# A change to a kernel

A Trainium2 kernel in raw Bass. Each change is traced through the code before it is run; then its result is given, and at the end why.

## The inputs

From the reference program:

~~~python
kernel_name = 'mk_xattn_ffn_d4_seqx_r4_a17d77'
~~~

The reference program's inputs, by name, type and shape:

~~~text
x: float32 [8, 256, 256]
ctx_1024: float32 [8, 77, 256]
fside_SxS2_0: float32 [256, 77]
L0_xattn_Wq: float32 [16, 256, 16]
L0_xattn_bq: float32 [16, 16]
L0_xattn_Wk: float32 [16, 256, 16]
L0_xattn_bk: float32 [16, 16]
L0_xattn_Wv: float32 [16, 256, 16]
L0_xattn_bv: float32 [16, 16]
L0_xattn_Wo: float32 [256, 256]
L0_xattn_bo: float32 [256]
L0_ffn_w1: float32 [1024, 256]
L0_ffn_conv_w: float32 [1024, 1, 3]
L0_ffn_conv_b: float32 [1024]
L0_ffn_w2: float32 [256, 1024]
L1_xattn_Wq: float32 [256, 256]
L1_xattn_Wk: float32 [256, 256]
L1_xattn_Wv: float32 [256, 256]
L1_xattn_Wp: float32 [256, 256]
L1_xattn_bp: float32 [256]
L1_xattn_ln_g: float32 [16]
L1_xattn_ln_b: float32 [16]
L1_ffn_in_proj_w: float32 [768, 256]
L1_ffn_in_proj_b: float32 [768]
L1_ffn_out_w: float32 [256, 256]
L1_ffn_out_b: float32 [256]
L1_ffn_gate_w: float32 [8, 256]
L1_ffn_gate_b: float32 [8]
L1_ffn_w1: float32 [8, 1024, 256]
L1_ffn_b1: float32 [8, 1024]
L1_ffn_w2: float32 [8, 256, 1024]
L1_ffn_b2: float32 [8, 256]
L1_ffn_ln1_g: float32 [256]
L1_ffn_ln1_b: float32 [256]
L1_ffn_ln2_g: float32 [256]
L1_ffn_ln2_b: float32 [256]
L2_xattn_Wq: float32 [256, 256]
L2_xattn_Wkv: float32 [256, 512]
L2_xattn_Wo: float32 [256, 256]
L2_xattn_rel_bias: float32 [32, 16]
L2_ffn_signatures_raw: float32 [64, 256]
L2_ffn_knot_values: float32 [8]
L2_ffn_temperature: float32 [1]
L2_ffn_compress_w1: float32 [256, 64]
L2_ffn_compress_b1: float32 [64]
L2_ffn_compress_w2: float32 [64, 2]
L2_ffn_compress_b2: float32 [2]
L2_ffn_spline_w1: float32 [64, 2, 16]
L2_ffn_spline_b1: float32 [64, 16]
L2_ffn_spline_w2: float32 [64, 16, 1]
L2_ffn_spline_b2: float32 [64, 1]
L2_ffn_directions: float32 [64, 256]
L2_ffn_norm_gamma: float32 [256]
L2_ffn_norm_beta: float32 [256]
L2_ffn_output_scale: float32 [1]
L3_ffn_weight: float32 [256, 256]
~~~

## The kernel

This version passes the check below. Parts that the changes do not touch are left out, as marked.

~~~python
# ... lines 1 to 3 stand in the diff
from concourse import mybir
F32 = mybir.dt.float32
BF16 = mybir.dt.bfloat16
U32 = mybir.dt.uint32
ALU = mybir.AluOpType
ACT = mybir.ActivationFunctionType
AX = mybir.AxisListType
P = 128
B = 8
S = 256
T = S // P
NT = B * T
D = 256
C = D // P
S2 = 77
H = 16
DH = D // H
# ... lines 21 to 23 left out
FC = FF // P
E = 8
G = 128
NTILES = 64
NCL = 8
TPC = NTILES // NCL
GRID = 16
COMP = 64
KNOTS = 8
BUCKETS = 32
NREL = S + S2 - 1
TABLE = 3 * GRID + GRID + 1 + D
EPS = 1e-5
ROUND = 1.5 * 2.0 ** 23
NORMS = ("ffn0", "norm2", "spline", "ctx3", "ffn3")
STAGES = ("att0", "ffn0", "att1", "qkv", "samp", "moe", "norm2", "att2", "route", "gates", "tail")
def relative_bucket(rel):
    half = BUCKETS // 2
# ... lines 42 to 51 left out
PACK1 = dict(before=P, in_w=C * 3 * D, in_b=3 * D, out_w=C * D, out_b=D, gate_w=C * E, gate_b=E, eb1=E * FC, eb2=D,
             ln1g=D, ln1b=D, ln2g=D, ln2b=D, onehot=NREL, rel=H)
PACK2 = dict(wq2=C * D, wk2=C * D, wv2=C * D, wo2=C * D,
             sig=D, knots=KNOTS, temp=1, oscale=1, cw1=C * COMP, cb1=1, cw2=2, cb2=2, table=TABLE,
             ng=D, nb=D, had=C * D, w3=C * D)
# ... lines 57 to 62 left out
        self.eng, self.sem, self.base, self.reg, self.per, self.n = eng, sem, 0, None, 0, 0
    def begin(self, reg, per):
        self.reg, self.per, self.n = reg, per, 0
# ... lines 66 to 69 left out
    def inc(self, ins):
        ins.then_inc(self.sem, 1)
        self.n += 1
        if self.reg is None:
            self.base += 1
            self.n = 0
    def sync(self):
        value = self.base + self.n
        if self.reg is not None:
            value = self.reg * self.per + value
        self.eng.wait_ge(self.sem, value)
    def link(self, ins):
        self.inc(ins)
        self.sync()
def program(nc, pack0, pack1, pack2, x_in, ctx_in, ctxT_in, w1T_in, w2T_in, ew1_in, ew2_in, out):
    with ExitStack() as ctx:
        def sb(name, shape, dt=F32):
            return ctx.enter_context(nc.sbuf_tensor(name, shape, dt))
        def sem(name):
            return ctx.enter_context(nc.semaphore(name))
        def sems(stage, *names):
            return {"stage": stage, **{n: sem(f"{stage}_{n}") for n in names}}
        X = sb("X", [P, NT, D])
        CTX = sb("CTX", [S2, B, D])
        CTXT = sb("CTXT", [P, C, B, S2])
        W0 = sb("W0", [P, N0])
        W1 = sb("W1", [P, N1])
# ... lines 97 to 99 left out
        identb = sb("identb", [P, P], BF16)
        neghalf = sb("neghalf", [P, NT * H])
        PS = ctx.enter_context(nc.psum_tensor("PS", [P, 8, 512], F32))
        assert N2 + KEEP0 <= N0, (N2 + KEEP0, N0)
        w = {}
        for tensor, pack, at in ((W0, PACK0, 0), (W1, PACK1, 0), (W0, PACK2, KEEP0)):
# ... lines 106 to 108 left out
        ident, ones, blk, iota = w["ident"], w["ones"], w["blk"], w["iota"]
        def kc(name, n):
            return w[name].rearrange("p (c n) -> p c n", c=C)
        def bank(b, n=512, at=0, parts=P):
            return PS[0:parts, b, at:at + n]
        class Cut:
            def __init__(self, tensor, at=0, end=None):
                self.t, self.at, self.end = tensor, at, end
            def __call__(self, n, parts=P, dt=F32):
                words = n if dt != BF16 else n // 2
                v = self.t[0:parts, self.at:self.at + words]
                self.at += words
                assert self.end is None or self.at <= self.end, (self.at, self.end)
                assert self.at <= self.t.shape[1], self.at
                return v.bitcast(BF16) if dt == BF16 else v
        small = sb("small", [P, 1024])
        csmall = Cut(small)
        stats = csmall(T * 6).rearrange("p (t s) -> p t s", t=T)
# ... lines 127 to 139 left out
        var_ready, rstd_ready, z_ready = (sem(n) for n in ("var_ready", "rstd_ready", "z_ready"))
        def nth(s, i):
            return i + B * NORMS.index(s["stage"])
        def ln_dve(ch, v, i, s, z, src=None):
# ... lines 144 to 172 left out
        CHUNKS = [min(P * c, HS - P) for c in range(NCH)]
# ... lines 174 to 184 left out
        QROWS = 32
# ... lines 186 to 210 left out
        cut = Cut(big, C * FF + FC * D, F_END)
# ... lines 212 to 274 left out
        def att_dve(v, ch, lay):
            s = at_
            def stats_of(j):
                b = j % 2
                if j >= 2:
                    v.wait_ge(s["z_ready"], SAMPLE(lay, j) - 1)
                for t in range(T):
                    ch.inc(v.bn_stats(a_stats[b][:, t, :], X[:, T * j + t, :]))
                ch.sync()
                for t in range(T):
                    ch.inc(v.bn_aggr(a_mv[b][:, t, :], a_stats[b][:, t, :]))
                ch.sync()
                v.tensor_scalar(a_ve[b], a_mv[b][:, :, 1], EPS, None, ALU.add).then_inc(s["var_ready"], 1)
# ... lines 288 to 319 left out
            def normed(u):
                o3 = bank(6 + u % 2, H * (DH + 1)).rearrange("p (h d) -> p h d", h=H)
                v.wait_ge(s["o_full"], PTILE(lay, u) + 1)
                if u:
                    v.wait_ge(s["on_ready"], PTILE(lay, u))
                ch.link(v.reciprocal(a_rec, o3[:, :, DH]))
                v.tensor_tensor(a_O.rearrange("p (h d) -> p h d", h=H), o3[:, :, 0:DH],
                                a_rec.unsqueeze(2).broadcast_to([P, H, DH]), ALU.mult).then_inc(s["on_ready"], 1)
# ... lines 328 to 332 left out
            def centered():
                v.wait_ge(in_ffn, 48)
                for name, wsum in zip(("wk1", "wq1"), a_wsum):
                    w3 = w[name].rearrange("p (g d) -> p g d", d=DH)
# ... lines 337 to 356 left out
            def keys_kept():
                for n in range(4):
                    m, half = n // 2, n % 2
                    v.wait_ge(s["k_psum"], 4 * lay + n + 1)
                    for w2 in range(2):
                        dst = a_KB[lay][:, m, w2, 4 * half:4 * half + 4, :].rearrange("p b s -> p (b s)")
                        src = bank(n, 4 * S2)
# ... lines 364 to 392 left out
            for u in range(NT + 1):
                i, odd = divmod(u, 2)
                if u >= 1:
                    normed(u - 1)
                if lay == 1 and odd and i + 2 < B:
                    head_normed(i + 2)
                if lay == 1 and not odd and i + 2 < B:
                    query_vars(i + 2)
                if u + 2 < NT:
                    scores(u + 2)
                if u >= 1:
# ... lines 404 to 409 stand in the diff
                        z_of(j)
                    else:
                        stats_of(j)
        def key_vars(v, ch, n):
            s = at_
            v.wait_ge(s["ksq_ready"], n + 1)
            ch.link(v.tensor_reduce(a_kvar[:, n * 2 * H:(n + 1) * 2 * H],
                                    a_ksq[:, n * 2 * D:(n + 1) * 2 * D].rearrange("p (g d) -> p g d", d=DH), AX.X, ALU.add))
# ... lines 418 to 429 left out
        def att_pool(g, lay):
# ... lines 431 to 434 left out
            def biased(j):
                bias = w["bo0" if lay == 0 else "bp1"].unsqueeze(1).broadcast_to([P, T, D])
                g.wait_ge(s["z_ready"], SAMPLE(lay, j) + 1)
                xs = X[:, T * j:T * j + T, :]
                g.tensor_tensor(xs, xs, bias, ALU.add).then_inc(s["xb_ready"], 1)
            def rstd_of(j):
                g.wait_ge(s["var_ready"], SAMPLE(lay, j) + 1)
                g.tensor_tensor(a_rstd[j % 2], a_ve[j % 2], neghalf[:, 0:T], ALU.pow).then_inc(s["rstd_ready"], 1)
# ... lines 443 to 490 left out
        def att_act(a, lay):
            s = at_
            scale = {0: DH ** -0.5, 1: 1.0, 2: 1.0}[lay]
            def taken(*key):
                a.wait_ge(s["ring_full"], ring[(lay,) + key] + 1)
            def extra(kind, j):
# ... lines 497 to 500 left out
                elif kind == "kt":
                    for m in range(C):
                        for w2 in range(2):
                            ins = a.activation(a_KB[lay][:, m, w2, j, :], bank(b, S2, m * S2), ACT.Identity,
                                               bias=a_bpar[:, w2:w2 + 1], scale=a_gpar[:, w2:w2 + 1])
# ... lines 506 to 672 left out
            def turned(u):
                pe.wait_ge(s["on_ready"], PTILE(lay, u) + 1)
                for c in range(C):
                    ins = pe.transpose(bank(6 + u % 2, P, c * P), a_O[:, c * P:(c + 1) * P], ident)
                ins.then_inc(s["ot_full"], 1)
# ... lines 678 to 724 left out
        cut = Cut(big)
# ... lines 726 to 731 left out
        cut = Cut(scr)
# ... lines 733 to 755 left out
        ffn0 = sems("ffn0", "wsum_ready", "wsum_psum", "taps_ready", "w_ready", "wide1_ready", "zT_psum", "zT_ready", "h_psum", "g_ready", "y_psum", "silu_ready", "amax_ready", "amaxT_psum",
                    "wide2_ready", "row2_psum", "row2_ready", "scaled_ready", "aq_ready", "o_psum", "o_kept")
        def ternary(ch, v, src, dst, inv):
            ch.link(v.tensor_scalar(src, src, inv, ROUND, ALU.mult, ALU.add))
            ch.link(v.tensor_scalar(src, src, ROUND, 1.0, ALU.subtract, ALU.min))
            ch.link(v.tensor_scalar(dst, src, -1.0, None, ALU.max))
# ... lines 762 to 764 left out
            def stats_of(i):
                b = i % 2
                for t in range(T):
                    ch.inc(v.bn_stats(f_stats[b][:, t, :], X[:, T * i + t, :]))
                ch.sync()
                for t in range(T):
                    ch.inc(v.bn_aggr(f_mv[b][:, t, :], f_stats[b][:, t, :]))
                ch.sync()
                v.tensor_scalar(f_ve[b], f_mv[b][:, :, 1], EPS, None, ALU.add).then_inc(var_ready, 1)
# ... lines 774 to 785 left out
                v.tensor_copy(f_wide1, f_deq.unsqueeze(2).broadcast_to([P, T, P])).then_inc(s["wide1_ready"], 1)
# ... lines 787 to 802 left out
                v.tensor_tensor(f_amax, f_top[:, 0, :], f_top[:, 1, :], ALU.max).then_inc(s["amax_ready"], 1)
# ... lines 804 to 842 left out
            v.sem_inc(s["w_ready"], 1)
# ... lines 844 to 865 left out
            def rstd_of(i):
                g.wait_ge(var_ready, i + 1)
                g.tensor_tensor(f_rstd[i % 2], f_ve[i % 2], neghalf[:, 0:T], ALU.pow).then_inc(rstd_ready, 1)
# ... lines 869 to 899 left out
            def normed(i):
                a.wait_ge(s["zT_psum"], i + 1)
                if i:
                    a.wait_ge(s["g_ready"], PAIRS * i)
                a.activation(f_row1, bank(4, S, S), ACT.Copy)
                a.activation(f_zT, bank(4).bitcast(BF16)[:, 0:C * S].rearrange("p (c s) -> p c s", c=C),
                             ACT.Copy).then_inc(s["zT_ready"], 1)
# ... lines 907 to 1024 left out
        cut = Cut(big)
# ... lines 1026 to 1029 left out
        cut = Cut(scr, FF * C + FC * D)
# ... lines 1031 to 1035 left out
        two = lambda view: [view() for _ in range(2)]
        cut = Cut(scr)
# ... lines 1038 to 1060 left out
        SLOT = sb("SLOT", [P, NT * 2], U32)
        SHARE = sb("SHARE", [P, NT, 2])
# ... lines 1063 to 1076 left out
        cut = Cut(scr, 8192)
# ... lines 1078 to 1087 left out
        qkv = sems("qkv", "var_ready", "rstd_ready", "z_ready", "zT_psum", "zT_ready", "qkv_psum", "q_evac", "v_evac", "z_kept", "bias_psum", "bias_ready")
# ... lines 1089 to 1097 left out
        def tiles(i, t=0, n=1):
# ... lines 1099 to 1117 left out
            v.tensor_scalar(q_rstd, q_mv[:, :, 1], EPS, None, ALU.add).then_inc(s["var_ready"], 1)
# ... lines 1119 to 1141 left out
            g.tensor_tensor(q_rstd, q_rstd, neghalf[:, 0:NT], ALU.pow).then_inc(s["rstd_ready"], 1)
# ... lines 1143 to 1150 left out
            a.sem_inc(s["zT_ready"], 2)
# ... lines 1152 to 1172 left out
            pe.sem_inc(s["zT_psum"], 2)
# ... lines 1174 to 1275 left out
                v.tensor_scalar(s_ve[u % 2], s_mv[u % 2][:, 1:2], EPS, None, ALU.add).then_inc(s["var_ready"], 1)
# ... lines 1277 to 1280 left out
            def normed(u):
                v.wait_ge(s["rstd_ready"], u + 1)
                v.wait_ge(s["y_taken"], turns(TAKES, u + 1))
                v.scalar_tensor_tensor(out=m_X1[:, tile_of(u), :], in0=s_yg[u % 2], scalar=s_rstd[u % 2], in1=w["ln1b"],
                                       op0=ALU.mult, op1=ALU.add).then_inc(s["x1_ready"], 1)
# ... lines 1286 to 1406 left out
            def rstd_of(u):
                g.wait_ge(s["var_ready"], u + 1)
                g.tensor_tensor(s_rstd[u % 2], s_ve[u % 2], neghalf[:, 0:1], ALU.pow).then_inc(s["rstd_ready"], 1)
# ... lines 1410 to 1485 left out
            def turned(u):
                pe.wait_ge(s["x1_ready"], u + 1)
                if u:
                    pe.wait_ge(s["xT_ready"], u)
                for c in range(C):
                    ins = pe.transpose(bank(7, P, c * P), m_X1[:, tile_of(u), c * P:(c + 1) * P], ident)
                ins.then_inc(s["xT_psum"], 1)
# ... lines 1493 to 1725 left out
            def rstd_of(i):
                g.wait_ge(var_ready, nth(s, i) + 1)
                g.tensor_tensor(n_rstd[i % 2], n_ve[i % 2], neghalf[:, 0:T], ALU.pow).then_inc(rstd_ready, 1)
# ... lines 1729 to 1771 left out
        cut = Cut(big)
        r_Z = cut(NT * D).rearrange("p (n d) -> p n d", n=NT)
        g_v, g_low, g_val, g_dif = (cut(NT * NCL) for _ in range(4))
        g_in, g_at = (cut(NT * NCL * (KNOTS - 1)).rearrange("p (n k) -> p n k", k=KNOTS - 1) for _ in range(2))
        r_OH = cut(NT * NTILES).rearrange("p (n c l) -> p n c l", n=NT, c=NCL)
        r_pick = cut(NT * NTILES)
        r_comp = cut(NT * 2).rearrange("p (n j) -> p n j", n=NT)
# ... lines 1779 to 1781 left out
        cut = Cut(scr)
# ... lines 1783 to 1791 left out
        r_h = [cut(S, parts=COMP) for _ in range(2)]
# ... lines 1793 to 1797 left out
        def route_dve(v, ch):
# ... lines 1799 to 1811 left out
            def stats_of(i):
                for t in range(T):
                    ch.inc(v.bn_stats(r_stats[i % 2][:, t, :], X[:, T * i + t, :]))
                ch.sync()
                for t in range(T):
                    ch.inc(v.bn_aggr(r_mv[i % 2][:, t, :], r_stats[i % 2][:, t, :]))
                ch.sync()
                v.tensor_scalar(r_ve[i % 2], r_mv[i % 2][:, :, 1], EPS, None, ALU.add).then_inc(s["var_ready"], 1)
            stats_of(0)
            stats_of(1)
            for i in range(B):
                v.wait_ge(s["rstd_ready"], i + 1)
# ... lines 1824 to 1832 left out
            v.tensor_tensor(r_comp, bank(3, NT * 2).rearrange("p (n j) -> p n j", n=NT), cb2, ALU.add).then_inc(s["cp_ready"], 1)
        def route_pool(g):
            s = route
            for i in range(B):
                g.wait_ge(s["var_ready"], i + 1)
                g.tensor_tensor(r_rstd[i % 2], r_ve[i % 2], neghalf[:, 0:T], ALU.pow).then_inc(s["rstd_ready"], 1)
        def route_act(a):
            s = route
            for i in range(B):
                a.wait_ge(s["zT_psum"], i + 1)
                a.activation(r_zT[i % 2], bank(0).rearrange("p (c n) -> p c n", c=C), ACT.Copy).then_inc(s["zT_ready"], 1)
                a.wait_ge(s["h_psum"], i + 1)
                a.activation(r_h[i % 2], bank(1 + i % 2, S, 0, COMP), ACT.Gelu, bias=w["cb1"][0:COMP, :]).then_inc(s["h_ready"], 1)
            a.wait_ge(s["cp_ready"], 1)
            a.activation(r_comp, r_comp, ACT.Tanh)
        def route_pe(pe):
            s = route
            cw1 = kc("cw1", COMP)
            pe.wait_ge(s["sig_ready"], 1)
            for c in range(C):
                ins = pe.transpose(bank(0, NTILES, c * NTILES), r_q[:, c * P:(c + 1) * P], ident[0:NTILES, 0:NTILES])
            ins.then_inc(s["sig_psum"], 1)
            pe.wait_ge(s["sigT_ready"], 1)
# ... lines 1856 to 1862 stand in the diff
                if i:
                    pe.wait_ge(s["zT_ready"], i)
                for t in range(T):
                    for c in range(C):
                        ins = pe.transpose(bank(0, P, c * S + t * P), r_Z[:, T * i + t, c * P:(c + 1) * P], ident)
                ins.then_inc(s["zT_psum"], 1)
                if i:
                    compressed(i - 1)
                pe.wait_ge(s["zT_ready"], i + 1)
                for k in range(C):
                    ins = pe.matmul(bank(1 + i % 2, S, 0, COMP), cw1[:, k, :], r_zT[i % 2][:, k, :], start=(k == 0), stop=(k == C - 1))
                ins.then_inc(s["h_psum"], 1)
# ... lines 1875 to 1880 left out
        def gates_dve(v, ch):
# ... lines 1882 to 1888 left out
            def calibrated(scores, turn):
                args = g_v.rearrange("p (b t c) -> p b t c", b=4, t=4) if turn == 0 else g_v.rearrange("p (n c) -> p n c", n=NT)
                v.tensor_scalar(args, scores, r_temp, -87.0, ALU.mult, ALU.max).then_inc(s["arg_ready"], 1)
                v.wait_ge(s["exp_ready"], turn + 1)
# ... lines 1893 to 1923 left out
            ch.link(v.tensor_reduce(r_sel, pick.rearrange("p n c l -> p n l c"), AX.X, ALU.add))
            first_max(calibrated(r_sel, 1), r_ohl)
            ch.link(v.tensor_tensor(r_OH, r_ohc.unsqueeze(3).broadcast_to([P, NT, NCL, TPC]),
                                    r_ohl.unsqueeze(2).broadcast_to([P, NT, NCL, TPC]), ALU.mult))
        def gates_pool(g):
            pass
        def gates_act(a):
            s = gates
# ... lines 1932 to 1949 stand in the diff
        f3_z = cut(T * D).rearrange("p (t d) -> p t d", t=T)
        f3_zT = cut(C * S).rearrange("p (c s) -> p c s", c=C)
# ... lines 1952 to 2221 stand in the diff
                sp.dma_start(out[i, :, :].rearrange("(t p) d -> p t d", p=P),
                             X[:, T * i:T * i + T, :]).then_inc(out_stored, 16)
            sp.wait_ge(out_stored, 16 * B)
        block = ctx.enter_context(nc.Block())
        @block.sync
        def _(sp):
            sp.dma_start(CTXT[:, :, :, :], ctxT_in.rearrange("(c p) b s -> p c b s", p=P)).then_inc(in_ctx, 16)
# ... lines 2229 to 2234 left out
            sp.dma_start(W1[:, :], pack1).then_inc(in_w2, 16)
# ... lines 2236 to 2241 left out
            sp.dma_start(CTX[:, :, :], ctx_in.rearrange("b s d -> s b d")).then_inc(in_ctx, 16)
# ... lines 2243 to 2380 left out
        ident=np.eye(P, dtype=np.float32), ones=np.ones((P, P), np.float32),
# ... lines 2382 to 2392 left out
        before=np.triu(np.ones((P, P), np.float32), 1),
        in_w=_rows(a["L1_ffn_in_proj_w"].T), in_b=_row(a["L1_ffn_in_proj_b"]),
        out_w=_rows(a["L1_ffn_out_w"].T), out_b=_row(a["L1_ffn_out_b"]),
# ... lines 2396 to 2408 left out
        oscale=_all(a["L2_ffn_output_scale"]), cw1=_rows(a["L2_ffn_compress_w1"]),
        cb1=_pad(a["L2_ffn_compress_b1"][:, None]), cw2=_pad(a["L2_ffn_compress_w2"]), cb2=_all(a["L2_ffn_compress_b2"]),
        table=np.concatenate([spline, spline], 0), ng=_all(a["L2_ffn_norm_gamma"]), nb=_all(a["L2_ffn_norm_beta"]),
# ... lines 2412 to 2420 left out
    for name, array in arrays.items():
        sent[name] = np.ascontiguousarray(array)
        args.append(nc.dram_tensor(name, array.shape, F32, kind="ExternalInput").ap())
# ... lines 2424 to 2427 left out
~~~

## The check

Each version is built for the chip and then run in the instruction-level simulator with its race detector on. The run must end, and the outputs must be finite and agree with the reference within bounds. A version can fail by a data race, a semaphore race, a deadlock, NaN or inf, wrong values, a read of memory that it has not written, or a refusal by the build. The simulator fills memory that was never written with NaN and refuses most reads of bytes that still belong to an earlier tile.

## Change 1, to the kernel above

~~~diff
--- before.py
+++ after.py
@@ -1,3 +1,4 @@
+import itertools
 from contextlib import ExitStack
 import numpy as np
 import concourse.bass as bass
@@ -404,6 +405,8 @@
                     residual(u - 1)
                 if lay == 0 and u == 5:
                     centered()
+                if lay == 2 and u in (12, 13):
+                    last_weights_dve(v, ch, u - 12)
                 j = i + AHEAD[lay] + 1
                 if j < B:
                     if odd:
@@ -1856,7 +1859,7 @@
             def compressed(i):
                 pe.wait_ge(s["h_ready"], i + 1)
                 for t in range(T):
-                    ins = pe.matmul(bank(3, 2, 2 * (T * i + t)), r_h[i % 2][:, t * P:(t + 1) * P], w["cw2"][0:COMP, :], start=True, stop=True)
+                    ins = pe.matmul(bank(3, 2, 2 * (t * B + i)), r_h[i % 2][:, t * P:(t + 1) * P], w["cw2"][0:COMP, :], start=True, stop=True)
                 return ins
             for i in range(B):
                 pe.wait_ge(s["z_kept"], i + 1)
@@ -1932,18 +1935,19 @@
             for turn in range(2):
                 a.wait_ge(s["arg_ready"], turn + 1)
                 a.activation(g_v, g_v, ACT.Exp, scale=-1.0).then_inc(s["exp_ready"], 1)
+                if turn == 0:
+                    last_weights_act(a)
         def gates_pe(pe):
-            pass
+            last_weights_pe(pe)
         cut = Cut(scr)
-        b_hh, b_h2 = (cut(T * GRID).rearrange("p (t g) -> p t g", t=T) for _ in range(2))
-        b_mag = cut(T)
+        b_hh, b_h2 = (cut(NT * GRID).rearrange("p (n g) -> p n g", n=NT) for _ in range(2))
+        b_mag = cut(NT)
+        b_oT, b_osT = (cut(B * P).rearrange("p (i n) -> p i n", i=B) for _ in range(2))
         b_y = cut(T * D).rearrange("p (t d) -> p t d", t=T)
-        b_xb = [cut(T * D).rearrange("p (t d) -> p t d", t=T) for _ in range(2)]
-        b_ohT = cut(P)
         b_ln = {}
         for kind in "scf":
             b_ln[kind] = (cut(T * 6).rearrange("p (t s) -> p t s", t=T), cut(T * 2).rearrange("p (t s) -> p t s", t=T),
-                          cut(T), cut(T))
+                          cut(T), cut(T), cut(T), cut(T))
         c_z = cut(T * D).rearrange("p (t d) -> p t d", t=T)
         c_zT = cut(C * S).rearrange("p (c s) -> p c s", c=C)
         c_aT = cut(S, parts=S2)
@@ -1952,270 +1956,313 @@
         h_q = cut(T * D).rearrange("p (t d) -> p t d", t=T)
         h_qb = cut(T * D, dt=BF16).rearrange("p (t d) -> p t d", t=T)
         h_qT = cut(C * S, dt=BF16).rearrange("p (c s) -> p c s", c=C)
+        h_y = [cut(T * D).rearrange("p (t d) -> p t d", t=T) for _ in range(2)]
+        cut = Cut(W1, P + PACK1["in_w"] + PACK1["in_b"] + PACK1["out_w"])
         h_n = cut(C * D).rearrange("p (c n) -> p c n", c=C)
         h_lt = cut(C * D).rearrange("p (c n) -> p c n", c=C)
         h_wb = cut(C * D, dt=BF16).rearrange("p (c n) -> p c n", c=C)
         h_w3T = cut(C * D, dt=BF16).rearrange("p (c n) -> p c n", c=C)
-        h_wide = cut(C * P).rearrange("p (c n) -> p c n", c=C)
+        h_wide = h_lt[:, :, 0:P]
         h_row = cut(D)
-        h_y = cut(T * D).rearrange("p (t d) -> p t d", t=T)
         h_wsc = csmall(C)
         h_winv = csmall(C)
         h_am = csmall(T)
-        h_sc = csmall(T)
+        h_sc = [csmall(T) for _ in range(2)]
         h_inv = csmall(T)
-        tail = sems("tail", "var_ready", "rstd_ready", "cz_ready",
-                    "fz_ready", "xb_ready", "par_psum", "par_used", "turn_psum", "turn_ready", "h_psum", "h_ready",
-                    "yc_psum", "yc_used", "w_ready", "wT_ready", "rot_psum", "q_ready", "qT_psum", "qT_ready",
+        h_round = csmall(2)
+        tail = sems("tail", "var_ready", "rstd_ready", "cz_ready", "fz_ready", "xb_ready", "par_psum", "o_psum", "o_ready",
+                    "h_psum", "h_ready", "yc_psum", "x2_ready", "w_ready", "wT_ready", "rot_psum", "q_ready", "qT_psum", "qT_ready",
                     "y3_psum", "x_ready")
+        for name, past in (("os_ready", "wide1_ready"), ("y_psum", "zT_psum"), ("y_used", "zT_ready"), ("x1_ready", "amax_ready"),
+                           ("c_psum", "amaxT_psum"), ("c_ready", "wide2_ready"), ("f_psum", "row2_psum"), ("f_ready", "row2_ready"),
+                           ("am_ready", "o_psum"), ("y3_used", "o_kept")):
+            tail[name] = ffn0[past]
+        PAST = ("os_ready", "y_psum", "y_used", "x1_ready", "c_psum", "c_ready", "f_psum", "f_ready", "am_ready", "y3_used")
+        def at(name, n):
+            return tail[name], n + (B if name in PAST else 0)
         def tail_norms():
-            for k in range(B + 1):
-                if k < B:
-                    yield ("s", k)
-                if k >= 1:
-                    yield ("f", k - 1)
-                if k < B:
-                    yield ("c", k)
-        b_norm = {key: n for n, key in enumerate(tail_norms())}
-        def tail_turns():
-            yield ("o", 0)
-            for k in range(B + 1):
-                if k + 1 < B:
-                    yield ("o", k + 1)
-                if k >= 1:
-                    yield ("f", k - 1)
-                if k < B:
-                    yield ("c", k)
-        b_turn = {key: n for n, key in enumerate(tail_turns())}
+            yield ("s", 0)
+            for j in range(B + 1):
+                if j < B:
+                    yield ("c", j)
+                if j >= 1:
+                    yield ("f", j - 1)
+                if j + 1 < B:
+                    yield ("s", j + 1)
+        b_var = {key: n + 1 for n, key in enumerate(tail_norms())}
+        b_rstd = {key: sum(1 if kind == "s" else 2 for kind, _ in itertools.islice(tail_norms(), n + 1))
+                  for n, key in enumerate(tail_norms())}
+        def rows(i):
+            return X[:, T * i:T * i + T, :]
+        def last_weights_dve(v, ch, part):
+            w3 = kc("w3", D)
+            if part == 0:
+                ch.inc(v.memset(h_round[:, 0:1], ROUND))
+                ch.inc(v.memset(h_round[:, 1:2], -ROUND))
+                ch.link(v.tensor_reduce(h_wsc, w3, AX.X, ALU.add, apply_absolute_value=True))
+                ch.link(v.tensor_scalar(h_wsc, h_wsc, 1.0 / D, 1e-5, ALU.mult, ALU.max))
+                ch.link(v.reciprocal(h_winv, h_wsc))
+                ch.link(v.tensor_tensor(h_n, w3, h_winv.unsqueeze(2).broadcast_to([P, C, D]), ALU.mult))
+                return
+            ch.inc(v.tensor_scalar(h_lt, h_n, -0.5, None, ALU.is_lt))
+            ch.link(v.tensor_scalar(h_n, h_n, 0.5, None, ALU.is_gt))
+            ch.link(v.tensor_tensor(h_wb, h_n, h_lt, ALU.subtract))
+            v.tensor_copy(h_wide, h_wsc.unsqueeze(2).broadcast_to([P, C, P])).then_inc(tail["w_ready"], 1)
+        def last_weights_pe(pe):
+            pe.wait_ge(tail["w_ready"], 1)
+            for o in range(C):
+                for c in range(C):
+                    pe.transpose(bank(0).bitcast(BF16)[:, c * D + o * P:c * D + (o + 1) * P],
+                                 h_wb[:, o, c * P:(c + 1) * P], identb[:, :])
+                ins = pe.transpose(bank(1, P, o * P), h_wide[:, o, :], ident)
+            ins.then_inc(qkv["bias_psum"], 1)
+        def last_weights_act(a):
+            a.wait_ge(qkv["bias_psum"], 2)
+            a.activation(h_w3T, bank(0).bitcast(BF16)[:, 0:C * D].rearrange("p (c n) -> p c n", c=C), ACT.Copy)
+            a.activation(h_row, bank(1, D), ACT.Copy).then_inc(tail["wT_ready"], 1)
         def tail_dve(v, ch):
             s = tail
-            w3 = kc("w3", D)
-            def stats_of(kind, i, src):
-                stats, mv_, ve_, rstd_ = b_ln[kind]
+            def magnitudes():
+                par = PS[:, 4:8, 0:4 * (4 * GRID + 1)].rearrange("p b (t k) -> p b t k", t=4)
+                by_bank = lambda m: m.rearrange("p (b t) g -> p b t g", b=4)
+                wide = [P, 4, 4, GRID]
+                comp, hh, h2 = by_bank(r_comp), by_bank(b_hh), by_bank(b_h2)
+                mag = b_mag.rearrange("p (b t) -> p b t", b=4)
+                v.wait_ge(s["par_psum"], 1)
+                ch.inc(v.tensor_tensor(hh, par[:, :, :, 0:GRID], comp[:, :, :, 0:1].broadcast_to(wide), ALU.mult))
+                ch.link(v.tensor_tensor(h2, par[:, :, :, GRID:2 * GRID], comp[:, :, :, 1:2].broadcast_to(wide), ALU.mult))
+                ch.link(v.tensor_tensor(b_hh, b_hh, b_h2, ALU.add))
+                ch.link(v.tensor_tensor(hh, par[:, :, :, 2 * GRID:3 * GRID], hh, ALU.add))
+                ch.link(v.tensor_scalar(b_hh, b_hh, 0.0, None, ALU.max))
+                ch.link(v.tensor_tensor(hh, par[:, :, :, 3 * GRID:4 * GRID], hh, ALU.mult))
+                ch.link(v.tensor_reduce(b_mag, b_hh, AX.X, ALU.add))
+                ch.link(v.tensor_tensor(mag, par[:, :, :, 4 * GRID], mag, ALU.add))
+                ch.link(v.tensor_scalar(b_mag, b_mag, w["oscale"], None, ALU.mult))
+                flat = r_OH.rearrange("p (i t) c l -> p i t (c l)", t=T)
+                for n in range(2):
+                    half = flat[:, 4 * n:4 * n + 4, :, :]
+                    size = b_mag.rearrange("p (t i) -> p i t", t=T)[:, 4 * n:4 * n + 4, :]
+                    v.tensor_tensor(half, half, size.unsqueeze(3).broadcast_to([P, 4, T, NTILES]), ALU.mult).then_inc(s["os_ready"], 1)
+            def stats_of(kind, src):
+                stats, mv_, ve_, rstd_, nm_, nmr_ = b_ln[kind]
                 for t in range(T):
                     ch.inc(v.bn_stats(stats[:, t, :], src(t)))
                 ch.sync()
                 for t in range(T):
                     ch.inc(v.bn_aggr(mv_[:, t, :], stats[:, t, :]))
                 ch.sync()
+                if kind != "s":
+                    v.tensor_scalar(nm_, mv_[:, :, 0], -1.0, None, ALU.mult)
                 v.tensor_scalar(ve_, mv_[:, :, 1], EPS, None, ALU.add).then_inc(s["var_ready"], 1)
-            def normed(kind, i, z):
-                stats, mv_, ve_, rstd_ = b_ln[kind]
-                v.wait_ge(s["rstd_ready"], b_norm[kind, i] + 1)
-                for t in range(T):
-                    ins = v.tensor_scalar(z[:, t, :], X[:, T * i + t, :], mv_[:, t, 0:1], rstd_[:, t:t + 1], ALU.subtract, ALU.mult)
-                ins.then_inc(s[kind + "z_ready"], 1)
             def curve(i):
-                par = PS[:, 0:2, 0:TABLE]
-                comp = r_comp[:, T * i:T * i + T, :]
-                wide = [P, T, GRID]
-                v.wait_ge(s["par_psum"], i + 1)
-                ch.inc(v.tensor_tensor(b_hh, par[:, :, 0:GRID], comp[:, :, 0:1].broadcast_to(wide), ALU.mult))
-                ch.link(v.tensor_tensor(b_h2, par[:, :, GRID:2 * GRID], comp[:, :, 1:2].broadcast_to(wide), ALU.mult))
-                ch.link(v.tensor_tensor(b_hh, b_hh, b_h2, ALU.add))
-                ch.link(v.tensor_tensor(b_hh, par[:, :, 2 * GRID:3 * GRID], b_hh, ALU.add))
-                ch.link(v.scalar_tensor_tensor(out=b_hh, in0=b_hh, scalar=0.0, in1=par[:, :, 3 * GRID:4 * GRID],
-                                               op0=ALU.max, op1=ALU.mult))
-                ch.link(v.tensor_reduce(b_mag, b_hh, AX.X, ALU.add))
-                ch.link(v.tensor_tensor(b_mag, par[:, :, 4 * GRID], b_mag, ALU.add))
-                ch.link(v.tensor_scalar(b_mag, b_mag, w["oscale"], None, ALU.mult))
-                for t in range(T):
-                    ins = v.scalar_tensor_tensor(out=b_y[:, t, :], in0=par[:, t, 4 * GRID + 1:TABLE], scalar=b_mag[:, t:t + 1],
-                                                 in1=r_Z[:, T * i + t, :], op0=ALU.mult, op1=ALU.add)
-                ins.then_inc(s["par_used"], 1)
-                v.wait_ge(s["par_used"], i + 1)
-                stats_of("s", i, lambda t: b_y[:, t, :])
+                mv_ = b_ln["s"][1]
+                v.wait_ge(*at("y_psum", i + 1))
+                if i:
+                    v.wait_ge(*at("x1_ready", i))
+                stats_of("s", lambda t: bank(i % 2, D, t * D))
+                for t in range(T):
+                    ins = v.scalar_tensor_tensor(out=b_y[:, t, :], in0=bank(i % 2, D, t * D), scalar=mv_[:, t, 0:1], in1=w["ng"],
+                                                 op0=ALU.subtract, op1=ALU.mult)
+                ins.then_inc(s["y_used"], 1)
             def curve_added(i):
-                stats, mv_, ve_, rstd_ = b_ln["s"]
-                v.wait_ge(s["rstd_ready"], b_norm["s", i] + 1)
+                rstd_ = b_ln["s"][3]
+                v.wait_ge(*at("y_used", i + 1))
+                v.wait_ge(s["rstd_ready"], b_rstd["s", i])
                 v.wait_ge(s["xb_ready"], i + 1)
                 for t in range(T):
-                    ch.inc(v.scalar_tensor_tensor(out=b_y[:, t, :], in0=b_y[:, t, :], scalar=mv_[:, t, 0:1], in1=w["ng"],
-                                                  op0=ALU.subtract, op1=ALU.mult))
-                ch.sync()
-                for t in range(T):
-                    ch.inc(v.scalar_tensor_tensor(out=X[:, T * i + t, :], in0=b_y[:, t, :], scalar=rstd_[:, t:t + 1],
-                                                  in1=b_xb[i % 2][:, t, :], op0=ALU.mult, op1=ALU.add))
-                ch.sync()
-                stats_of("c", i, lambda t: X[:, T * i + t, :])
-            def context_added(i):
+                    ins = v.scalar_tensor_tensor(out=X[:, T * i + t, :], in0=b_y[:, t, :], scalar=rstd_[:, t:t + 1],
+                                                 in1=X[:, T * i + t, :], op0=ALU.mult, op1=ALU.add)
+                ins.then_inc(s["x1_ready"], 1)
+                v.wait_ge(*at("x1_ready", i + 1))
+                stats_of("c", lambda t: X[:, T * i + t, :])
+            def mixed(i):
                 v.wait_ge(s["yc_psum"], i + 1)
-                xt = X[:, T * i:T * i + T, :]
-                v.tensor_tensor(xt, bank(4).rearrange("p (t d) -> p t d", t=T), xt, ALU.add).then_inc(s["yc_used"], 1)
-                v.wait_ge(s["yc_used"], i + 1)
-                stats_of("f", i, lambda t: X[:, T * i + t, :])
+                stats_of("f", lambda t: bank(4, D, t * D))
             def rotated(i):
                 v.wait_ge(s["rot_psum"], i + 1)
-                rot = bank(5).rearrange("p (t d) -> p t d", t=T)
-                ch.link(v.tensor_reduce(h_am, rot, AX.X, ALU.max, apply_absolute_value=True))
-                ch.link(v.tensor_scalar(h_sc, h_am, 1e-5, 1.0 / 7.0, ALU.max, ALU.mult))
-                ch.link(v.reciprocal(h_inv, h_sc))
-                for t in range(T):
-                    ch.inc(v.tensor_scalar(h_q[:, t, :], rot[:, t, :], h_inv[:, t:t + 1], ROUND, ALU.mult, ALU.add))
-                ch.sync()
-                v.tensor_scalar(h_qb, h_q, ROUND, None, ALU.subtract).then_inc(s["q_ready"], 1)
-            def ternary_added(i):
+                ch.link(v.tensor_reduce(h_am, bank(5).rearrange("p (t d) -> p t d", t=T), AX.X, ALU.max, apply_absolute_value=True))
+                ch.link(v.tensor_scalar(h_sc[i % 2], h_am, 1e-5, 1.0 / 7.0, ALU.max, ALU.mult))
+                v.reciprocal(h_inv, h_sc[i % 2]).then_inc(s["am_ready"], 1)
+            def ternary(i):
                 v.wait_ge(s["y3_psum"], i + 1)
-                for t in range(T):
-                    ch.inc(v.scalar_tensor_tensor(out=h_y[:, t, :], in0=bank(7, D, t * D), scalar=h_sc[:, t:t + 1], in1=h_row,
-                                                  op0=ALU.mult, op1=ALU.mult))
-                ch.sync()
-                xt = X[:, T * i:T * i + T, :]
-                v.tensor_tensor(xt, xt, h_y, ALU.add).then_inc(s["x_ready"], 1)
-                v.wait_ge(s["x_ready"], i + 1)
-            ch.link(v.tensor_reduce(h_wsc, w3, AX.X, ALU.add, apply_absolute_value=True))
-            ch.link(v.tensor_scalar(h_wsc, h_wsc, 1.0 / D, 1e-5, ALU.mult, ALU.max))
-            ch.inc(v.tensor_copy(h_wide, h_wsc.unsqueeze(2).broadcast_to([P, C, P])))
-            ch.link(v.reciprocal(h_winv, h_wsc))
-            ch.link(v.tensor_tensor(h_n, w3, h_winv.unsqueeze(2).broadcast_to([P, C, D]), ALU.mult))
-            ch.inc(v.tensor_scalar(h_lt, h_n, -0.5, None, ALU.is_lt))
-            ch.link(v.tensor_scalar(h_n, h_n, 0.5, None, ALU.is_gt))
-            v.tensor_tensor(h_wb, h_n, h_lt, ALU.subtract).then_inc(s["w_ready"], 1)
-            for k in range(B + 2):
-                if k < B:
-                    curve(k)
-                if k >= 2:
-                    rotated(k - 2)
-                if 1 <= k <= B:
-                    context_added(k - 1)
-                if k < B:
-                    curve_added(k)
-                if 1 <= k <= B:
-                    normed("f", k - 1, f3_z)
-                if k < B:
-                    normed("c", k, c_z)
-                if k >= 2:
-                    ternary_added(k - 2)
+                if i >= 2:
+                    v.wait_ge(s["x_ready"], i - 1)
+                for t in range(T):
+                    ins = v.scalar_tensor_tensor(out=h_y[i % 2][:, t, :], in0=bank(7, D, t * D), scalar=h_sc[i % 2][:, t:t + 1],
+                                                 in1=h_row, op0=ALU.mult, op1=ALU.mult)
+                ins.then_inc(s["y3_used"], 1)
+            magnitudes()
+            curve(0)
+            for j in range(B + 3):
+                if j < B:
+                    curve_added(j)
+                if 1 <= j <= B:
+                    mixed(j - 1)
+                if j + 1 < B:
+                    curve(j + 1)
+                if 0 <= j - 2 < B:
+                    rotated(j - 2)
+                if 0 <= j - 3 < B:
+                    ternary(j - 3)
         def tail_pool(g):
             s = tail
             def rstd_of(kind, i):
-                stats, mv_, ve_, rstd_ = b_ln[kind]
-                g.wait_ge(s["var_ready"], b_norm[kind, i] + 1)
+                stats, mv_, ve_, rstd_, nm_, nmr_ = b_ln[kind]
+                g.wait_ge(s["var_ready"], b_var[kind, i])
+                if kind != "s" and i:
+                    g.wait_ge(s[kind + "z_ready"], i)
                 g.tensor_tensor(rstd_, ve_, neghalf[:, 0:T], ALU.pow).then_inc(s["rstd_ready"], 1)
+                if kind != "s":
+                    g.wait_ge(s["rstd_ready"], b_rstd[kind, i] - 1)
+                    g.tensor_tensor(nmr_, nm_, rstd_, ALU.mult).then_inc(s["rstd_ready"], 1)
             def based(i):
-                if i >= 2:
-                    g.wait_ge(s["var_ready"], b_norm["c", i - 2] + 1)
-                g.tensor_tensor(b_xb[i % 2], X[:, T * i:T * i + T, :], w["nb"].unsqueeze(1).broadcast_to([P, T, D]),
-                                ALU.add).then_inc(s["xb_ready"], 1)
+                g.tensor_tensor(rows(i), rows(i), w["nb"].unsqueeze(1).broadcast_to([P, T, D]), ALU.add).then_inc(s["xb_ready"], 1)
+            def finished(i):
+                g.wait_ge(*at("y3_used", i + 1))
+                g.wait_ge(s["x2_ready"], i + 1)
+                g.tensor_tensor(rows(i), rows(i), h_y[i % 2], ALU.add).then_inc(s["x_ready"], 1)
             based(0)
-            for k in range(B + 1):
-                if k < B:
-                    rstd_of("s", k)
-                if k >= 1:
-                    rstd_of("f", k - 1)
-                if k < B:
-                    rstd_of("c", k)
-                if k + 1 < B:
-                    based(k + 1)
+            based(1)
+            rstd_of("s", 0)
+            for j in range(B + 3):
+                if j < B:
+                    rstd_of("c", j)
+                if 1 <= j <= B:
+                    rstd_of("f", j - 1)
+                if j + 1 < B:
+                    rstd_of("s", j + 1)
+                if j + 2 < B:
+                    based(j + 2)
+                if 0 <= j - 3 < B:
+                    finished(j - 3)
         def tail_act(a):
             s = tail
+            def normed(kind, i, z, src):
+                rstd_, nmr_ = b_ln[kind][3], b_ln[kind][5]
+                a.wait_ge(s["rstd_ready"], b_rstd[kind, i])
+                if i:
+                    a.wait_ge(*at(kind + "_psum", i))
+                for t in range(T):
+                    ins = a.activation(z[:, t, :], src(t), ACT.Identity, bias=nmr_[:, t:t + 1], scale=rstd_[:, t:t + 1])
+                ins.then_inc(s[kind + "z_ready"], 1)
             def turned(kind, i):
-                a.wait_ge(s["turn_psum"], b_turn[kind, i] + 1)
-                if kind == "o":
-                    ins = a.activation(b_ohT, bank(2, P), ACT.Copy)
-                else:
-                    ins = a.activation(c_zT if kind == "c" else f3_zT, bank(2).rearrange("p (c n) -> p c n", c=C), ACT.Copy)
-                ins.then_inc(s["turn_ready"], 1)
-            turned("o", 0)
-            a.wait_ge(qkv["bias_psum"], 2)
-            a.activation(h_w3T, bank(7).bitcast(BF16)[:, 0:C * D].rearrange("p (c n) -> p c n", c=C),
-                         ACT.Copy).then_inc(s["wT_ready"], 1)
-            a.activation(h_row, bank(6, D), ACT.Copy).then_inc(s["wT_ready"], 1)
-            for k in range(B + 2):
-                if k + 1 < B:
-                    turned("o", k + 1)
-                if k >= 2:
-                    a.wait_ge(s["qT_psum"], k - 1)
-                    a.activation(h_qT, bank(6).bitcast(BF16)[:, 0:C * S].rearrange("p (c s) -> p c s", c=C),
+                a.wait_ge(*at(kind + "_psum", i + 1))
+                a.activation(c_zT if kind == "c" else f3_zT, bank(2 if kind == "c" else 6).rearrange("p (c n) -> p c n", c=C),
+                             ACT.Copy).then_inc(s[kind + "_ready"], 1)
+            for n in range(4):
+                a.wait_ge(s["o_psum"], n + 1)
+                a.activation((b_oT if n < 2 else b_osT)[:, 4 * (n % 2):4 * (n % 2) + 4, :],
+                             bank(2 + n % 2).rearrange("p (i n) -> p i n", i=4), ACT.Copy).then_inc(s["o_ready"], 1)
+            for j in range(B + 3):
+                if 0 <= j - 3 < B:
+                    a.wait_ge(s["qT_psum"], j - 3 + 1)
+                    a.activation(h_qT, bank(3, S, S).bitcast(BF16).rearrange("p (c s) -> p c s", c=C),
                                  ACT.Copy).then_inc(s["qT_ready"], 1)
-                if 1 <= k <= B:
-                    turned("f", k - 1)
-                if k < B:
-                    turned("c", k)
-                    a.wait_ge(s["h_psum"], k + 1)
+                if j < B:
+                    normed("c", j, c_z, lambda t: X[:, T * j + t, :])
+                if 1 <= j <= B:
+                    normed("f", j - 1, f3_z, lambda t: bank(4, D, t * D))
+                if j < B:
+                    turned("c", j)
+                    a.wait_ge(s["h_psum"], j + 1)
                     a.activation(c_aT, bank(3, S, 0, S2), ACT.Gelu_apprx_tanh).then_inc(s["h_ready"], 1)
+                if 1 <= j <= B:
+                    a.activation(rows(j - 1), bank(4).rearrange("p (t d) -> p t d", t=T), ACT.Copy).then_inc(s["x2_ready"], 1)
+                    turned("f", j - 1)
+                if 0 <= j - 2 < B:
+                    i = j - 2
+                    a.wait_ge(*at("am_ready", i + 1))
+                    for t in range(T):
+                        ins = a.activation(h_q[:, t, :], bank(5, D, t * D), ACT.Identity, bias=h_round[:, 0:1], scale=h_inv[:, t:t + 1])
+                    ins.then_inc(s["q_ready"], 1)
+                    a.wait_ge(s["q_ready"], 2 * i + 1)
+                    a.activation(h_qb, h_q, ACT.Identity, bias=h_round[:, 1:2]).then_inc(s["q_ready"], 1)
         def tail_pe(pe):
             pe.wait_ge(in_ctx, 32)
             s = tail
             had = kc("had", D)
+            NPAR = 4 * GRID + 1
+            def curve(i):
+                pe.wait_ge(s["o_ready"], 3 + i // 4)
+                if i >= 2:
+                    pe.wait_ge(*at("y_used", i - 1))
+                for t in range(T):
+                    lanes = slice(t * NTILES, (t + 1) * NTILES)
+                    pe.matmul(bank(i % 2, D, t * D), ident, r_Z[:, T * i + t, :], start=True, stop=False)
+                    ins = pe.matmul(bank(i % 2, D, t * D), b_osT[lanes, i, :], w["table"][lanes, NPAR:TABLE], start=False, stop=True)
+                ins.then_inc(s["y_psum"], 1)
             def turn(kind, i):
-                n = b_turn[kind, i]
-                if n:
-                    pe.wait_ge(s["turn_ready"], n)
-                if kind == "o":
-                    ins = pe.transpose(bank(2, P), r_OH[:, T * i:T * i + T, :, :].rearrange("p n c l -> p (n c l)"), ident)
-                else:
-                    z = c_z if kind == "c" else f3_z
-                    pe.wait_ge(s[kind + "z_ready"], i + 1)
+                z = c_z if kind == "c" else f3_z
+                pe.wait_ge(s[kind + "z_ready"], i + 1)
+                if i:
+                    pe.wait_ge(*at(kind + "_ready", i))
+                for t in range(T):
+                    for c in range(C):
+                        ins = pe.transpose(bank(2 if kind == "c" else 6, P, c * S + t * P), z[:, t, c * P:(c + 1) * P], ident)
+                ins.then_inc(s[kind + "_psum"], 1)
+            def onehots(n):
+                for i in range(4 * n, 4 * n + 4):
+                    ins = pe.transpose(bank(2 + n, P, (i % 4) * P), r_OH[:, T * i:T * i + T, :, :].rearrange("p n c l -> p (n c l)"), ident)
+                ins.then_inc(s["o_psum"], 1)
+            onehots(0)
+            onehots(1)
+            for n in range(NT):
+                if n % 8 == 0:
+                    pe.wait_ge(s["o_ready"], n // 8 + 1)
+                lanes = slice((n % T) * NTILES, (n % T + 1) * NTILES)
+                ins = pe.matmul(bank(4 + 2 * (n % T) + n // 8, NPAR, (n // T % 4) * NPAR), b_oT[lanes, n // T, :], w["table"][lanes, 0:NPAR],
+                                start=True, stop=True)
+            ins.then_inc(s["par_psum"], 1)
+            for n in range(2):
+                pe.wait_ge(*at("os_ready", n + 1))
+                onehots(n)
+            curve(0)
+            curve(1)
+            for j in range(B + 3):
+                if 0 <= j - 3 < B:
+                    i = j - 3
+                    pe.wait_ge(s["q_ready"], 2 * i + 2)
                     for t in range(T):
                         for c in range(C):
-                            ins = pe.transpose(bank(2, P, c * S + t * P), z[:, t, c * P:(c + 1) * P], ident)
-                ins.then_inc(s["turn_psum"], 1)
-            def parameters(i):
-                pe.wait_ge(s["turn_ready"], b_turn["o", i] + 1)
-                if i:
-                    pe.wait_ge(s["par_used"], i)
-                for t in range(T):
-                    ins = pe.matmul(bank(t, TABLE), b_ohT[t * NTILES:(t + 1) * NTILES, :], w["table"][t * NTILES:(t + 1) * NTILES, :],
-                                    start=True, stop=True)
-                ins.then_inc(s["par_psum"], 1)
-            turn("o", 0)
-            parameters(0)
-            pe.wait_ge(s["w_ready"], 1)
-            for o in range(C):
-                for c in range(C):
-                    pe.transpose(bank(7).bitcast(BF16)[:, c * D + o * P:c * D + (o + 1) * P],
-                                 h_wb[:, o, c * P:(c + 1) * P], identb[:, :])
-                ins = pe.transpose(bank(6, P, o * P), h_wide[:, o, :], ident)
-            ins.then_inc(qkv["bias_psum"], 1)
-            for k in range(B + 2):
-                if k + 1 < B:
-                    turn("o", k + 1)
-                    parameters(k + 1)
-                if k >= 2:
-                    i = k - 2
-                    pe.wait_ge(s["q_ready"], i + 1)
-                    if i == 0:
-                        pe.wait_ge(s["wT_ready"], 2)
-                    else:
-                        pe.wait_ge(s["qT_ready"], i)
-                    for t in range(T):
-                        for c in range(C):
-                            ins = pe.transpose(bank(6).bitcast(BF16)[:, c * S + t * P:c * S + (t + 1) * P],
+                            ins = pe.transpose(bank(3, S, S).bitcast(BF16)[:, c * S + t * P:c * S + (t + 1) * P],
                                                h_qb[:, t, c * P:(c + 1) * P], identb[:, :])
                     ins.then_inc(s["qT_psum"], 1)
                     pe.wait_ge(s["qT_ready"], i + 1)
                     if i:
-                        pe.wait_ge(s["x_ready"], i)
+                        pe.wait_ge(*at("y3_used", i))
                     for t in range(T):
                         for c in range(C):
                             ins = pe.matmul(bank(7, D, t * D), h_qT[:, c, t * P:(t + 1) * P], h_w3T[:, c, :], start=(c == 0), stop=(c == C - 1))
                     ins.then_inc(s["y3_psum"], 1)
-                if 1 <= k <= B:
-                    i = k - 1
-                    turn("f", i)
-                    pe.wait_ge(s["turn_ready"], b_turn["f", i] + 1)
+                if j < B:
+                    turn("c", j)
+                if 1 <= j <= B:
+                    turn("f", j - 1)
+                if j < B:
+                    pe.wait_ge(*at("c_ready", j + 1))
+                    for c in range(C):
+                        ins = pe.matmul(bank(3, S, 0, S2), CTXT[:, c, j, :], c_zT[:, c, :], start=(c == 0), stop=(c == C - 1))
+                    ins.then_inc(s["h_psum"], 1)
+                if 1 <= j <= B:
+                    i = j - 1
+                    pe.wait_ge(*at("f_ready", i + 1))
                     if i:
-                        pe.wait_ge(s["q_ready"], i)
+                        pe.wait_ge(s["q_ready"], 2 * i - 1)
                     for t in range(T):
                         for c in range(C):
                             ins = pe.matmul(bank(5, D, t * D), f3_zT[:, c, t * P:(t + 1) * P], had[:, c, :], start=(c == 0), stop=(c == C - 1))
                     ins.then_inc(s["rot_psum"], 1)
-                if k < B:
-                    turn("c", k)
-                    pe.wait_ge(s["turn_ready"], b_turn["c", k] + 1)
-                    if k:
-                        pe.wait_ge(s["h_ready"], k)
-                    for c in range(C):
-                        ins = pe.matmul(bank(3, S, 0, S2), CTXT[:, c, k, :], c_zT[:, c, :], start=(c == 0), stop=(c == C - 1))
-                    ins.then_inc(s["h_psum"], 1)
-                if k < B:
-                    pe.wait_ge(s["h_ready"], k + 1)
-                    if k:
-                        pe.wait_ge(s["yc_used"], k)
+                if j < B:
+                    if j:
+                        pe.wait_ge(s["x2_ready"], j)
+                    pe.wait_ge(*at("x1_ready", j + 1))
+                    pe.wait_ge(s["h_ready"], j + 1)
                     for t in range(T):
-                        ins = pe.matmul(bank(4, D, t * D), c_aT[:, t * P:(t + 1) * P], CTX[:, k, :], start=True, stop=True)
+                        pe.matmul(bank(4, D, t * D), ident, X[:, T * j + t, :], start=True, stop=False)
+                        ins = pe.matmul(bank(4, D, t * D), c_aT[:, t * P:(t + 1) * P], CTX[:, j, :], start=False, stop=True)
                     ins.then_inc(s["yc_psum"], 1)
+                if j + 2 < B:
+                    curve(j + 2)
         def out_sp(sp):
             for i in range(B):
                 sp.wait_ge(tail["x_ready"], i + 1)
~~~

### Trace

1. Hunks, in order.
 - `itertools` import, used by `b_rstd`.
 - `att_dve`, lay 2, u 12 and 13: calls `last_weights_dve`, which writes `h_*` now cut from W1.
 - `compressed`: bank 3 column becomes `2 * (t * B + i)`.
 - `gates_act`/`gates_pe`: the w3 transposes move here, into banks 0 and 1.
 - Scratch: `b_hh`, `b_mag`, `b_oT`, `b_osT`, two `h_y`, split `h_sc`, new `h_round`, `nm_`/`nmr_` in `b_ln`; `b_xb`, `b_ohT` removed.
 - Semaphores: 20 fresh tail ones against 21 before, plus ten aliases of ffn0 ones offset by B.
 - Tail bodies of DVE, Pool, ACT and PE rewritten.

2. Space. The W1 cut starts at 128+1536+768+512 = 2944. It takes 512+512+256+256+256 = 1792 words and ends at 4736. The fixed parts of PACK1 alone, without `eb1`, reach 2944+256+16+8+256+1024+332+16 = 4852, so it fits. Scratch changes by about +448+14+2048+512+12−1024−128−2048 = −166 words. `small` grows by 4 words under the `Cut` assert.

3. Does att2 still need the overwritten W1 bytes? The words written there (`h_n`, `h_lt`, `h_wb`, 2944 to 4224) lie over `out_b`, the gate and expert biases, and the norm vectors. Their names belong to the qkv, samp, moe and norm2 stages, all before att2 in `STAGES`. `h_w3T` and `h_row`, which reach `onehot`, are written only in gates. Hidden att2 scratch in W1 cannot be judged; no printed line puts any there.

4. Preparation order. `h_wide` aliases `h_lt`; `ch.link` on the subtract, which reads `h_lt`, comes before the `tensor_copy`, so the overwrite is ordered. `w_ready` 1 then covers `h_wb` and `h_wide`. The pack2 load wait for `w3` on DVE is not printed; att2 already works from pack2's `wq2`.

5. Banks 0 and 1 in gates. In route PE waits `zT_ready` 8 at i=7, so ACT has read bank 0. `compressed(6)` waits `h_ready` 7, so bank 1 is read. ACT waits `qkv["bias_psum"]` 2, as the old tail did. PE needs only `w_ready`, so no cycle. The consumers of `h_w3T` and `h_row` no longer wait on `wT_ready`, but PE waits `qT_ready` from later ACT work. ACT is strict FIFO, and DVE's `ternary` follows through `y3_psum`.

6. Layout of the parameters. For n = 2i+t the bank is 4+2t+i//4 and the slot i%4, so flat index 4(2t+i//4)+i%4 = 8t+i. That equals `t * B + i`, the new `r_comp` order. Case n=15: i=7, t=1, bank 7, slot 3, index 15; correct. `b_mag` read as `(t i)` agrees. Four slots of 65 are 260 words, inside a bank. The [4,4,16] operands need three free dimensions; only one input per instruction is PSUM.

7. Row tiles. The Trainium skill's PSUM page warns that writes of different row tiles into one bank collide. Parameter matmuls put lanes 0–63 in banks 4 and 5 and lanes 64–127 in banks 6 and 7. In `curve`, both halves use bank `i % 2`, but the t=1 `ident` matmul over all 128 rows stands between the two 64-row ones and shares row groups with each, so the half-row tiles are not free to run side by side.

8. Accumulation. Could the t=1 `start=True` damage t=0? It clears the bank's bits, not its data, and the t=0 group is already finished. The same holds for `yc` in bank 4. Value: r_Z + mag·table is the old `b_y`, and X plus context is the old `context_added`.

9. One-hots. First pass: `o_ready` 1 covers samples 0–3, 2 covers 4–7. DVE scales `r_OH` after `par_psum`, which follows the first transposes on PE, where matmuls complete in order. The second pass waits `os_ready` 9 and 10. `curve(0)` needs `o_ready` 3, `curve(4)` needs 4; both match. The tail's first read of `r_OH` has no printed wait in either version; the stage glue is left out.

10. Counts for norms. Order: s0, c0, s1, c1, f0, s2 and so on. DVE issues `curve_added(j)`, `mixed(j-1)`, `curve(j+1)`: same order. Pool matches. `b_rstd` gives s0=1, c0=3, s1=4, c1=6, f0=8; `nmr_` waits one less. Reuse of `nm_`/`ve_` for c: DVE first waits rstd of s(j), which Pool issues after c(j−1). For `mixed(7)`, `yc_psum` 8 implies `x2_ready` 7, after ACT used f(6). Pool waits `cz_ready`/`fz_ready` before rewriting `rstd_`.

11. Bank 3 holds h in columns 0–255 and qT in 256–511. Can PE write one while ACT reads the other? PE waits `qT_ready` i+1 before the h matmul, and `h_ready` j+1 before leaving trip j; closed both ways. Bank 4: DVE statistics, then ACT through rstd, then `x2_ready` frees it. Bank 5: `am_ready` orders ACT after DVE; rot(i) waits `q_ready` 2i−1. Banks 2, 6 and 7 use `c_ready`, `f_ready`, `y3_used`.

12. Buffers. `h_inv` is rewritten only after `rot_psum` i+2, which waits `q_ready` 2i+1. `h_qb` is rewritten after ACT's `qT_psum` wait. `h_y[i%2]` waits `x_ready` i−1. `b_y` and `rstd_` of s are held by `x1_ready`. ACT's `h_q` read waits `q_ready` 2i+1.

13. Deadlock by hand. j=0: c0, h0, yc0, `curve(2)` on `y_used` 1. j=2: PE rot(1) waits q(0), last on ACT in that trip; ACT needs h(2) and `f_psum` 2, both earlier on PE, and `rotated(0)`, which needs rot(0) and `curve(3)` from PE trip 1. j=3: qT(0) needs `q_ready` 2, available. j=8: rot(7) needs 13, from q(6) in ACT trip 8. j=10: y3(7), `ternary(7)`, `finished(7)`; the stores get `x_ready` 8.

14. Aliases assume each ffn0 semaphore ended at B. Per-sample waits such as `zT_psum` i+1 show that form; several increments lie in omitted lines.

15. No printed line yields a fault. The riskiest access is DVE's write into W1 during att2; printed stage order places those weights' users earlier, and the `ch.link` chain with `w_ready` orders the new data. The forecast is a pass, with residual risk in ffn0 counts and hidden att2 lines.

Verdict before the run: it passes the check (chance of passing: 77 in 100).

### Result

The version failed with a data race.

~~~text
PsumBankConflict: PSUM bank conflict (core 0): PE WRITE(PS) and the earlier PE WRITE(PS) both use PSUM bank 0, partitions 0-31, and nothing orders them: the earlier instruction is PE instruction #4132 and engine PE is only synchronized with PE instructions through #4126. PSUM collision: two Tensor Engine matmuls from different row tiles (stationary operands at SBUF partitions 0 and 64, tiling mode 64x128) write the same PSUM bank quadrant (partitions 0-127 and 0-127) without ordering. The PE array runs different row tiles of one tiling mode concurrently; on trn2 this is NRT error 1004 (PSUM_COLLISION) at 4 or more fp32 columns per matmul and silently wrong sums at 1-2 columns.
Prior Instruction I-8413 :  PE Matmult out=[dt.float32@PS_set:[[4096, 128], [1, 256]]] in=[dt.float32@W0_set+2840:[[5384, 64], [1, 256]], dt.float32@scr_set+1552:[[12288, 64], [1, 128]]] start_tensor_calc=False stop_tensor_calc=True tile_size=(64, 128) tile_position=(0, 0) 
Current Instruction I-8415 :  PE Matmult out=[dt.float32@PS_set+256:[[4096, 128], [1, 256]]] in=[dt.float32@W0_set+347416:[[5384, 64], [1, 256]], dt.float32@scr_set+787984:[[12288, 64], [1, 128]]] start_tensor_calc=False stop_tensor_calc=True tile_size=(64, 128) tile_position=(64, 0)  update:S[ffn0_zT_psum]++1
~~~

## Trying a fix

The message names two PE writes to bank 0: the earlier, I-8413, has its stationary operand at partition 0, the current one, I-8415, at partition 64. They are the two `b_osT[lanes, i, :]` matmuls of `curve(0)`: `lanes` is 0-63 for t=0 and 64-127 for t=1, but `bank(i % 2, D, t * D)` puts both into bank 0. No wait stands between them, and the `ident` matmul between them supplies no ordering for the checker. Step 7 wrongly took it for one. Every sample repeats this. A repair must make the second half wait for completion of the first. Counting `y_psum` per half does so and keeps both banks for alternating samples. The parameter matmuls already give each row tile its own banks.

~~~diff
--- before.py
+++ after.py
@@ -2057,5 +2057,5 @@
             def curve(i):
                 mv_ = b_ln["s"][1]
-                v.wait_ge(*at("y_psum", i + 1))
+                v.wait_ge(*at("y_psum", T * (i + 1)))
                 if i:
                     v.wait_ge(*at("x1_ready", i))
@@ -2188,8 +2188,10 @@
                     pe.wait_ge(*at("y_used", i - 1))
                 for t in range(T):
+                    if t:
+                        pe.wait_ge(*at("y_psum", T * i + t))
                     lanes = slice(t * NTILES, (t + 1) * NTILES)
                     pe.matmul(bank(i % 2, D, t * D), ident, r_Z[:, T * i + t, :], start=True, stop=False)
                     ins = pe.matmul(bank(i % 2, D, t * D), b_osT[lanes, i, :], w["table"][lanes, NPAR:TABLE], start=False, stop=True)
-                ins.then_inc(s["y_psum"], 1)
+                    ins.then_inc(s["y_psum"], 1)
             def turn(kind, i):
                 z = c_z if kind == "c" else f3_z
~~~

For sample i, PE waits for count 2i+1 past the offset before its t=1 matmuls, and DVE waits for 2i+2, so both halves have landed before it reads. The next use of a bank already waits on `y_used`, which follows that DVE wait. PE waits only for its own earlier matmul, so no cycle arises. The offset B for the reused semaphore and later accesses hidden by this early stop remain the risks. Chance of passing: 83 in 100.

The patched version passed the check.

The run confirms that ordering the two halves ends the reported conflict and that the doubled `y_psum` counts agree with their waits; the patched version was not run on a chip. It cures the fault and keeps the alternating banks. The wait was not the only possible repair, as the try's "must" says: a bank of its own for each half, as in the parameter matmuls, would also keep the two row tiles apart. The wait stands ahead of the t=1 `ident` matmul, so that full-row matmul is held too, although the reported pair needed only the table matmul held.

## Why change 1 failed

The deciding rule is the one on the Trainium skill's PSUM page: different row tiles may not access one bank at the same time, and software must order them. That page reports error 1004 measured for such writes at 4 or more columns. Before the change, `parameters` wrote its two row tiles to `bank(t, TABLE)`, a separate bank for each. Whether the intervening full-row matmul would always keep these two apart on a chip was not tried.

The trace in hindsight. Step 7 went wrong. It quoted the row-tile rule, found both halves in bank `i % 2`, and then closed the matter because the `ident` matmul "shares row groups with each, so the half-row tiles are not free to run side by side". That took an unsynchronized matmul for an order between its neighbours that the checker would count. The printed `curve` in `tail_pe` of the failing version has its only waits, on `o_ready` and `y_used`, before the `t` loop, and its only increment, `y_psum`, after it. Program order on the PE queue was not enough for the checker; the patched version passes with a wait on a completion count between the halves.

The same step's parameter check holds: `4 + 2 * (n % T) + n // 8` keeps the halves in different banks. Step 15 fails with step 7: it says no printed line yields a fault, and it ranked the W1 write as riskiest.

To carry over. When matmuls from different row tiles of one tiling mode, such as K=64 ones at stationary partitions 0 and 64, write the same quadrant of one PSUM bank, look for a semaphore wait, direct or through a chain, or an explicit drain, that holds the second until the first has completed, or give each row tile its own bank; a full-row matmul queued between them does not count as such a wait for the checker.
